# A change to a kernel

A Trainium2 kernel in raw Bass. Each change is traced through the code before it is run; then its result is given, and at the end why.

## The inputs

From the reference program:

~~~python
kernel_name = 'mk_prb_d2_jaxref_r8_8cc7d2'
~~~

The reference program's inputs, by name, type and shape:

~~~text
L0_attn_x: float32 [8, 512, 128]
L0_attn_W_qkv: float32 [128, 384]
L0_attn_b_qkv: float32 [384]
L0_ffn_sW1: float32 [1, 128, 512]
L0_ffn_sb1: float32 [1, 512]
L0_ffn_sW2: float32 [1, 512, 128]
L0_ffn_sb2: float32 [1, 128]
L0_ffn_rW1: float32 [15, 128, 256]
L0_ffn_rb1: float32 [15, 256]
L0_ffn_rW2: float32 [15, 256, 128]
L0_ffn_rb2: float32 [15, 128]
L0_ffn_gW: float32 [128, 15]
L0_ffn_gb: float32 [15]
L1_attn_norm_w: float32 [128]
L1_attn_norm_b: float32 [128]
L1_attn_in_proj_w: float32 [128, 512]
L1_attn_conv_w: float32 [256, 4]
L1_attn_conv_b: float32 [256]
L1_attn_x_proj_w: float32 [256, 160]
L1_attn_dt_proj_w: float32 [128, 256]
L1_attn_dt_proj_b: float32 [256]
L1_attn_A_log: float32 [256, 16]
L1_attn_D_param: float32 [256]
L1_attn_out_proj_w: float32 [256, 128]
L1_ffn_w_router: float32 [16, 128]
L1_ffn_gate_up_proj: float32 [16, 128, 512]
L1_ffn_down_proj: float32 [16, 256, 128]
L1_ffn_w_gate: float32 [256, 128]
L1_ffn_w_up: float32 [256, 128]
L1_ffn_w_down: float32 [128, 256]
~~~

## The kernel

This version passes the check below. Parts that the changes do not touch are left out, as marked.

~~~python
import concourse.bass as bass
from concourse import mybir
from contextlib import ExitStack, contextmanager
F32 = mybir.dt.float32
BF16 = mybir.dt.bfloat16
I32 = mybir.dt.int32
ALU = mybir.AluOpType
ACT = mybir.ActivationFunctionType
AX = mybir.AxisListType
P = 128
B, L, D = 8, 512, 128
T = L // P
NT = B * T
# ... lines 14 to 21 left out
class Chain:
    def __init__(self, eng, sem, base=0):
        self.eng, self.sem, self.base, self.n = eng, sem, base, 0
# ... lines 25 to 27 left out
    def settle(self):
        self.eng.wait_ge(self.sem, self.base + self.n)
# ... lines 30 to 43 left out
def load_stacks(sp, R, b, u, hf):
    hs, cols = slice(hf * HH, (hf + 1) * HH), slice(hf * HH * L, (hf + 1) * HH * L)
    for name, rows in (("q", Q_ROWS), ("k", K_ROWS)):
        src, dst = R[name + "_dram"].rearrange("b c (p h) t -> b c p (h t)", p=HD), R[name + "s"]
        for lo, hi in ROW_RUNS:
# ... lines 49 to 51 left out
            else:
                part = src[bass.ds(b, 1), c:c + hi - lo, :, cols].rearrange("o c p t -> (o c) p t")
            sp.dma_start(dst[HD * lo:HD * hi, u, hs].rearrange("p h t -> p (h t)"), part).then_inc(R["stacked"][u][hf], 16)
def norm_and_project(nc, ctx, A, R):
    with ExitStack() as own:
        def sb(name, shape, dt):
            return own.enter_context(nc.sbuf_tensor(name, shape, dt))
        def ps(name, shape, dt=F32):
            return own.enter_context(nc.psum_tensor(name, shape, dt))
        def sem(name):
            return nc.alloc_semaphore(name)
# ... lines 63 to 77 stand in the diff
        bv = sb("bv", [P, D], F32)
        gb = sb("gb", [P, E], F32)
        p_T = ps("p_T", [P, L])
        p_q = ps("p_q", [P, L])
        p_k = ps("p_k", [P, L])
        p_v = ps("p_v", [P, T, D])
        p_g = ps("p_g", [P, T, E])
        ident_set = sem("ident_set")
        weights_in = sem("weights_in")
# ... lines 87 to 94 left out
        xn_out, xT_out = [sem(f"xn_out{u}") for u in range(2)], [sem(f"xT_out{u}") for u in range(2)]
        qk_out = [sem(f"qk_out{u}") for u in range(2)]
        x_d = A["x"].rearrange("b (t p) d -> b p t d", p=P)
# ... lines 98 to 104 stand in the diff
                    sp.dma_start(bqk[H * c:H * (c + 1), n:n + 1],
                                 A["bqkv"][n * D:(n + 1) * D].rearrange("(h c) -> c h", c=HD)[c].unsqueeze(1),
                                 allow_slow_non_contiguous=True).then_inc(weights_in, 16)
            sp.dma_start(bv[:], A["bqkv"][2 * D:3 * D].partition_broadcast(P)).then_inc(weights_in, 16)
            sp.dma_start(gb[:], A["gb"].partition_broadcast(P)).then_inc(weights_in, 16)
            def load_x(b, u, first):
                if not first:
                    sp.wait_ge(summed, b - 1)
                sp.dma_start(x_t[:, u], x_d[bass.ds(b, 1)].rearrange("o p t d -> (o p) t d")).then_inc(x_in[u], 16)
            def copy_xn(b, u):
                sp.wait_ge(xn_done, b + 1)
                sp.dma_start(R["xn"][:, bass.ds(b * T, T), :], xn_t[:, u]).then_inc(xn_out[u], 16)
                sp.wait_ge(T_kept, b + 1)
                sp.dma_start(R["xnT"][:, bass.ds(b * L, L)], xT_t[:, u]).then_inc(xT_out[u], 16)
            def store_qk(b, u):
                sp.wait_ge(part3, b + 1)
                for n, dst in ((0, R["q_dram"]), (1, R["k_dram"])):
                    sp.dma_start(dst[bass.ds(b, 1)].rearrange("o c p t -> (o p) c t"), qk_p[:, u, n]).then_inc(qk_out[u], 16)
# ... lines 123 to 143 left out
                sp.wait_ge(xn_out[u], 16 * (B // 2))
                sp.wait_ge(xT_out[u], 16 * (B // 2))
        @block.gpsimd
# ... lines 147 to 152 stand in the diff
            nc.gpsimd.affine_select(out=ident[:], in_=ident[:], compare_op=ALU.not_equal, fill=1.0, base=0,
                                    pattern=[[-1, P]], channel_multiplier=1).then_inc(ident_set, 1)
            for n, stacks in enumerate((R["qs"], R["ks"])):
                nc.gpsimd.memset(stacks[:].bitcast(F32), 0.0).then_inc(stacks_zero, 1)
            pool.wait_ge(weights_in, 16 * (4 + 2 * HD))
            for n in range(2):
                nc.gpsimd.tensor_copy(wqk[:, n].rearrange("k (c h) -> k c h", c=HD),
                                      wqkv[:, n * D:(n + 1) * D].rearrange("k (h c) -> k c h", c=HD)).then_inc(w_turned, 1)
            with pool.Fori(0, B // 2) as i:
                for u in range(2):
                    b = i * 2 + u
                    rows = bass.ds(b * T, T)
# ... lines 165 to 167 left out
                    nc.gpsimd.tensor_tensor(R["acc"][:, rows, :], x_t[:, u], xn_t[:, u], ALU.add).then_inc(summed, 1)
        @block.vector
        def _(dve):
            dve.wait_ge(weights_in, 16 * (4 + 2 * HD))
# ... lines 172 to 194 left out
            def project(b, u):
                dve.wait_ge(vg_done, b + 1)
                nc.vector.tensor_tensor(R["v"][:, bass.ds(b * T, T), :], p_v[:],
                                        bv[:].unsqueeze(1).to_broadcast([P, T, D]), ALU.add).then_inc(vg_kept, 1)
                dve.wait_ge(part1, b + 1)
                nc.vector.tensor_tensor(qk_r[:, u], qk_f[:, u], qk_p[:, u, :, 0], ALU.subtract).then_inc(rest1, 1)
                nc.vector.tensor_tensor(R["logits"][:, bass.ds(b * T, T), :], p_g[:],
                                        gb[:].unsqueeze(1).to_broadcast([P, T, E]), ALU.add).then_inc(vg_kept, 1)
            def third_part(b, u):
                dve.wait_ge(part2, b + 1)
                nc.vector.tensor_tensor(qk_p[:, u, :, 2], qk_r[:, u], qk_p[:, u, :, 1], ALU.subtract).then_inc(part3, 1)
# ... lines 206 to 223 left out
        def _(act):
            act.wait_ge(weights_in, 16 * (4 + 2 * HD))
            def square(b, u):
                act.wait_ge(xc_done, b + 1)
                nc.scalar.activation(sq_t[:, u], xc_t[:, u], ACT.Square).then_inc(sq_done, 1)
# ... lines 229 to 261 left out
        def _(pe):
# ... lines 263 to 265 left out
            def batch(b, u, first):
                pe.wait_ge(xn_done, b + 1)
                for t in range(T):
                    last = nc.tensor.transpose(p_T[:, t * P:(t + 1) * P], xn_t[:, u, t], R["ident"][:])
                last.then_inc(T_done, 1)
                pe.wait_ge(T_kept, b + 1)
                if not first:
                    pe.wait_ge(a_act, b * 2)
                nc.tensor.matmul(p_q[:], wqk[:, 0], xT_t[:, u], start=True, stop=True).then_inc(q_done, 1)
                nc.tensor.matmul(p_k[:], wqk[:, 1], xT_t[:, u], start=True, stop=True).then_inc(k_done, 1)
                if not first:
                    pe.wait_ge(vg_kept, b * 2)
                for t in range(T):
                    nc.tensor.matmul(p_v[:, t], xT_t[:, u, t * P:(t + 1) * P], wqkv[:, 2 * D:3 * D], start=True, stop=True)
                for t in range(T):
                    last = nc.tensor.matmul(p_g[:, t], xT_t[:, u, t * P:(t + 1) * P], gw[:], start=True, stop=True)
                last.then_inc(vg_done, 1)
# ... lines 283 to 287 left out
def attention(nc, ctx, A, R):
    with ExitStack() as own:
        def sb(name, shape, dt):
            return own.enter_context(nc.sbuf_tensor(name, shape, dt))
        def ps(name, shape, dt=F32):
            return own.enter_context(nc.psum_tensor(name, shape, dt))
        def sem(name):
            return nc.alloc_semaphore(name)
# ... lines 296 to 302 left out
        at = sb("at", [P, 2, H, T, HD], F32)
# ... lines 304 to 310 left out
        p_o = ps("p_o", [P, L])
# ... lines 312 to 318 left out
        o_kept, to_done, at_done, added = sem("o_kept"), sem("to_done"), sem("at_done"), sem("added")
# ... lines 320 to 324 left out
        identb_set, scattered, loaded = sem("identb_set"), sem("scattered"), sem("aloaded")
# ... lines 326 to 331 left out
        def _(sp):
# ... lines 333 to 339 left out
            for u in range(2):
                sp.dma_start(ks[SR:MR, u], ones[:].unsqueeze(1).to_broadcast([3, H, L])).then_inc(ones_in, 16)
            for h in range(2):
                place_max(0, 0, h, 1 + h)
            sp.wait_ge(zeros_set, 1)
            for table in (R["atable"], R["btable"]):
                n = table.shape[0] // P
# ... lines 347 to 352 stand in the diff
                sp.wait_ge(at_done, b * 4 + 4)
                sp.dma_start(R["at_dram"][u].rearrange("(h p c) -> p h c", h=H, p=P),
                             at[:, u].rearrange("p h t c -> p h (t c)")).then_inc(at_out, 16)
                sp.wait_ge(at_out, b * 16 + 16)
                sp.dma_start(att[:, u], R["at_dram"][u].rearrange("(t p d) -> p t d", t=T, p=P)).then_inc(at_in, 16)
            def batch(b, u, first=False, maxima=True, stacks=True):
                for hf in range(2):
                    if stacks:
                        sp.wait_ge(pv_done, b * UNITS + (hf + 1) * (UNITS // 2))
                        load_stacks(sp, R, b + 2, u, hf)
                    if maxima:
                        place_max(b + 1, 1 - u, hf, b * 2 + 3 + hf)
                reshape_out(b, u, first)
            for u in range(2):
                batch(u, u, first=True)
            with sp.Fori(1, B // 2 - 1) as i:
                for u in range(2):
# ... lines 370 to 376 stand in the diff
            nc.gpsimd.memset(zeros[:], 0.0).then_inc(zeros_set, 1)
            nc.gpsimd.tensor_copy(R["identb"][:], R["ident"][:]).then_inc(identb_set, 1)
            nc.gpsimd.memset(va[:], 0.0).then_inc(va_zero, 1)
            pool.wait_ge(va_zero, 1)
            nc.gpsimd.memset(va[:, :, :, :, HD], 1.0).then_inc(va_zero, 1)
            def place_v(b, u):
                nc.gpsimd.tensor_copy(va[:, u, :, :, 0:HD],
                                      R["v"][:, bass.ds(b * T, T), :].rearrange("p t (h c) -> p t h c", c=HD)).then_inc(va_set, 1)
            def batch(b, u, more):
                rows = bass.ds(b * T, T)
                pool.wait_ge(at_in, b * 16 + 16)
                nc.gpsimd.tensor_tensor(R["acc"][:, rows, :], R["acc"][:, rows, :], att[:, u], ALU.add).then_inc(added, 1)
                if more:
                    place_v(b + 2, u)
# ... lines 391 to 404 left out
            pool.wait_ge(scattered, 16 * R["aslot"].shape[1] * NT)
        @block.tensor
        def _(pe):
# ... lines 408 to 432 left out
            def products(b, u, w, first):
                g, t = w // T, w % T
                if t == 0 and not (first and g == 0):
                    pe.wait_ge(o_kept, b * 4 + g)
# ... lines 437 to 441 left out
            def turn_out(b, g, more):
                pe.wait_ge(o_kept, b * 4 + g + 1)
# ... lines 444 to 450 left out
                    last = nc.tensor.transpose(p_m[:, t * P:(t + 1) * P], os_t[:, t::T], R["ident"][:])
# ... lines 452 to 511 left out
            def batch(b, first, more=True):
                for w in range(UNITS):
                    for x in range(2):
                        act.wait_ge(st_done, b * (2 * UNITS) + 2 * w + x + 1)
                        if x == 0 and not (first and w < 2):
                            act.wait_ge(pv_done, b * UNITS + w - 1)
                        nc.scalar.activation(pr[:, w % 2, 2 * x:2 * x + 2], p_st[:, x], ACT.Exp).then_inc(exp_done, 1)
                    if w == 0 and not first:
                        keep_out(b - 1, 3)
                    elif w % T == 0 and w > 0:
                        keep_out(b, w // T - 1, first and w == T)
                    if w == 1:
                        keep_max(b, 1)
                    if w == UNITS // 2 + 4 and more:
                        keep_max(b + 1, 0)
# ... lines 527 to 593 left out
def most_tiles(rows, experts):
    return rows // P - 1 + experts
def route(nc, R, tag, w, E, K, TILES, logits=None, shared=None):
    gate, slot, chosen, owner = R[tag + "gate"], R[tag + "slot"], R[tag + "chosen"], R[tag + "owner"]
    with ExitStack() as own:
        def sb(name, shape, dt=F32):
            return own.enter_context(nc.sbuf_tensor(tag + name, shape, dt))
        def sem(name):
# ... lines 602 to 608 stand in the diff
        is_max = sb("is_max", [P, NT, E])
        key = sb("key", [P, NT, E])
        first_key = sb("first_key", [P, NT])
        pick = sb("pick", [P, K, NT, E])
        picked = sb("picked", [P, E, NT], BF16)
        total = sb("total", [P, E, NT])
        reset = sb("reset", [P, E, NT])
        run = sb("run", [P, E, NT])
        over = t_rows
        tiles = sb("tiles", [P, E])
        cum = sb("cum", [P, E])
        base = sb("base", [P, E])
        place = total
        prod = key
        slot_f = sb("slot_f", [P, K, NT])
        owner_f = sb("owner_f", [P, TILES])
        p_rank = own.enter_context(nc.psum_tensor(tag + "p_rank", [P, E, NT], F32))
        p_total = own.enter_context(nc.psum_tensor(tag + "p_total", [P, E, NT], F32))
        tables, chain, picked_set, counted = sem("tables"), sem("chain"), sem("picked_set"), sem("counted")
# ... lines 628 to 637 left out
        def _(act):
            if logits is not None:
                act.wait_ge(shifted, 1)
                nc.scalar.activation(w, w, ACT.Exp).then_inc(expd, 1)
                shared.act(act)
        @block.gpsimd
        def _(pool):
            exact = dict(allow_small_or_imprecise_dtypes=True)
            nc.gpsimd.iota(e_no[:], [[0, NT], [1, E]], base=0, channel_multiplier=0, **exact).then_inc(tables, 1)
            nc.gpsimd.memset(ones[:], 1.0).then_inc(tables, 1)
            nc.gpsimd.memset(reset[:], 1.0).then_inc(tables, 1)
            pool.wait_ge(tables, 3)
            nc.gpsimd.memset(reset[:, :, 0], 0.0).then_inc(tables, 1)
# ... lines 651 to 657 stand in the diff
        def _(pe):
            def count():
                pe.wait_ge(tables, 7)
# ... lines 661 to 663 left out
            if shared is None:
# ... lines 665 to 675 left out
        def _(dve):
            steps = Chain(dve, chain)
            def step(ins):
                steps.add(ins)
                steps.settle()
            def by_row(x):
                return x.unsqueeze(2).to_broadcast([P, NT, E])
            tt, stt = nc.vector.tensor_tensor, nc.vector.scalar_tensor_tensor
            if logits is not None:
                step(nc.vector.tensor_reduce(top[:, 0], logits, AX.X, ALU.max))
                tt(w, logits, by_row(top[:, 0]), ALU.subtract).then_inc(shifted, 1)
# ... lines 687 to 690 left out
            dve.wait_ge(tables, 7)
# ... lines 692 to 708 left out
            step(tt(over[:], run[:, :, NT - 1:NT].to_broadcast([P, E, NT]), t_rows[:], ALU.is_gt))
            step(nc.vector.tensor_reduce(tiles[:], over[:], AX.X, ALU.add))
            step(nc.vector.tensor_tensor_scan(cum[:], ones[:, 0:E], tiles[:], 0.0, ALU.mult, ALU.add))
            step(tt(base[:], cum[:], tiles[:], ALU.subtract))
            step(tt(place[:], run[:], total[:], ALU.subtract))
            step(tt(place[:], place[:], p_rank[:], ALU.add))
            step(stt(out=place[:], in0=base[:].unsqueeze(2).to_broadcast([P, E, NT]), scalar=float(P), in1=place[:],
                     op0=ALU.mult, op1=ALU.add))
            for k in range(K):
# ... lines 718 to 725 stand in the diff
GROUP = 4
def whole(tiles):
    return -(-tiles // GROUP) * GROUP
PER_LOAD = 4
def load_first(sp, R, tag, w1_d, loaded):
    sp.dma_start(R[tag + "w1"][:], w1_d.rearrange("e p f -> p e f")).then_inc(loaded, 16)
def load_second(sp, R, tag, w2_d, loaded):
    E, C = w2_d.shape[0], w2_d.shape[1] // P
    starts = range(0, E, PER_LOAD)
    for lo in starts:
        hi = min(lo + PER_LOAD, E)
# ... lines 737 to 743 stand in the diff
    CF = W2.shape[1] // E
    owner = R[tag + "owner"]
    GROUPS = TILES // GROUP
    with ExitStack() as own:
        def sb(name, shape, dt=F32):
            return own.enter_context(nc.sbuf_tensor(tag + name, shape, dt))
        def sem(name):
            return nc.alloc_semaphore(tag + name)
# ... lines 752 to 755 left out
        b1 = None if gated else sb("b1t", [P, 3, GROUP, CF])
        hid = sb("hid", [P, 2, GROUP, CF, P])
        sil = sb("sil", [P, GROUP, CF, P]) if gated else None
        y = sb("y", [P, 3, GROUP, D])
        p_x = own.enter_context(nc.psum_tensor(tag + "p_x", [P, GROUP * P], F32))
        p_h = [own.enter_context(nc.psum_tensor(tag + f"p_h{n}", [P, 4, P], F32)) for n in range(GROUP)]
# ... lines 762 to 768 stand in the diff
        t_out = table_out.rearrange("(j p) d -> p j d", p=P)
        block = own.enter_context(nc.Block())
        def all_groups(eng, group, lo=0, hi=GROUPS):
            loops = hi // 6
            for g in range(lo, 6):
                group(g, g, 0, True)
            if loops > 1:
                with eng.Fori(1, loops) as i:
# ... lines 777 to 781 left out
        def _(sp):
            def load(g, u, i, first):
                if not (first and u < 3):
                    sp.wait_ge(x_turned, g - 2)
                sp.dma_start(xs[:, u % 3], t_in[:, bass.ds(g * GROUP, GROUP), :]).then_inc(group_in[u % 3], 16)
            def store(g, u, i, first):
                sp.wait_ge(y_kept, g + 1)
                sp.dma_start(t_out[:, bass.ds(g * GROUP, GROUP), :], y[:, u % 3]).then_inc(group_out[u % 3], 16)
            def both(g, u, i, first):
# ... lines 791 to 798 stand in the diff
            for n in range(3):
                sp.wait_ge(group_out[n], 16 * len(range(n, GROUPS, 3)))
        @block.tensor
        def _(pe):
# ... lines 803 to 807 left out
                    last = nc.tensor.transpose(p_x[:, n * P:(n + 1) * P], xs[:, u % 3, n], R["ident"][:])
# ... lines 809 to 819 left out
            def product(g, u, n, first):
                pe.wait_ge(hid_done, g * GROUP + n + 1)
                pe.wait_ge(w2_kept, (g * GROUP + n + 1) * (1 if gated else 2))
# ... lines 823 to 843 left out
        def _(act):
# ... lines 845 to 854 left out
            def group(g, u, i, first):
# ... lines 856 to 859 left out
                for n in range(GROUP):
                    act.wait_ge(h_done, g * GROUP + n + 1)
                    if gated:
                        if not (first and u == 0):
                            act.wait_ge(hid_done, g * GROUP + n - GROUP + 1)
                        nc.scalar.activation(sil[:, n], p_h[n][:, 0:CF], ACT.Silu).then_inc(sil_done, 1)
                    else:
# ... lines 867 to 869 left out
                        for c in range(CF):
                            last = nc.scalar.activation(hid[:, u % 2, n, c], p_h[n][:, c], ACT.Gelu,
# ... lines 872 to 874 left out
            all_groups(act, group)
            g = GROUPS
            keep_y(g - 2, (g - 2) % 6, (g - 2) // 6, False)
# ... lines 878 to 885 stand in the diff
                nc.vector.tensor_copy(w1[:, n], W1[:, bass.ds(e, 1), :]).then_inc(w1_kept, 1)
                if n == 0 and not (first and u < 3):
                    dve.wait_ge(y_done, g - 2)
                if not gated:
                    nc.vector.tensor_copy(b1[:, u % 3, n], R["b1T"][:, bass.ds(e * CF, CF)]).then_inc(w2_kept, 1)
                nc.vector.tensor_copy(w2[:, u % 3, n], W2[:, bass.ds(e * CF, CF), :]).then_inc(w2_kept, 1)
            def hide(g, u, n, first):
# ... lines 893 to 895 left out
                nc.vector.tensor_tensor(hid[:, u % 2, n], sil[:, n], p_h[n][:, CF:C1], ALU.mult).then_inc(hid_done, 1)
            def group(g, u, i, first):
                _, e = nc.values_load_multi_w_load_instructions(
                    owner[0:1, bass.ds(g * GROUP, GROUP)], engines=[dve.engine], min_val=0, max_val=E - 1)
                for n in range(GROUP):
                    if gated and not (first and u == 0):
# ... lines 902 to 904 left out
            if gated:
                for n in range(GROUP):
                    hide(GROUPS - 1, (GROUPS - 1) % 6, n, False)
def load_shared_expert(sp, A, R, E):
# ... lines 909 to 918 stand in the diff
            return own.enter_context(nc.sbuf_tensor("s_" + name, shape, dt))
# ... lines 920 to 944 stand in the diff
        for c in range(CS):
            if not (first and c < 2):
                pe.wait_ge(self.hs_done, b * CS + c - 1)
            nc.tensor.matmul(self.p_h[:, c % 2], R["sw1"][:, c * P:(c + 1) * P], R["xnT"][:, bass.ds(b * L, L)],
                             start=True, stop=True).then_inc(self.h_done, 1)
        pe.wait_ge(self.hs_done, b * CS + CS)
        if not first:
            pe.wait_ge(self.o_kept, b)
        for t in range(T):
            for c in range(CS):
                last = nc.tensor.matmul(self.p_o[:, t], self.hs(u, c)[:, t * P:(t + 1) * P], R["sw2"][:, c],
                                        start=c == 0, stop=c == CS - 1)
# ... lines 957 to 978 stand in the diff
        def keep_out(b, u, first):
            act.wait_ge(self.o_done, b + 1)
            if not first:
                act.wait_ge(self.o_added, b - 1)
            nc.scalar.activation(self.kept[:, u], self.p_o[:], ACT.Copy).then_inc(self.o_kept, 1)
        act.wait_ge(self.b_turned, 1)
        nc.scalar.activation(R["b1T"][:], self.p_g[:, 0:R["b1rows"].shape[0]], ACT.Copy).then_inc(self.b_kept, 1)
        act.wait_ge(self.b_kept, 1)
        def batch(b, u, first):
            for c in range(CS):
                act.wait_ge(self.h_done, b * CS + c + 1)
                if c == 0 and not first:
                    act.wait_ge(self.o_done, b - 1)
                nc.scalar.activation(self.hs(u, c), self.p_h[:, c % 2], ACT.Gelu,
                                     bias=R["b1T"][:, S0 + c:S0 + c + 1]).then_inc(self.hs_done, 1)
            keep_out(b, u, first)
        for u in range(2):
            batch(u, u, True)
        with act.Fori(1, B // 2) as i:
            for u in range(2):
# ... lines 999 to 1004 stand in the diff
                rows = R["acc"][:, bass.ds(b * T, T), :]
                pool.wait_ge(self.o_kept, b + 1)
# ... lines 1007 to 1036 stand in the diff
    steps.add(nc.vector.tensor_reduce(stat[:, 1], src, AX.X, ALU.add))
    steps.settle()
    steps.add(nc.vector.tensor_scalar(stat[:, 0], stat[:, 1], 1.0 / D, None, ALU.mult))
# ... lines 1040 to 1044 left out
    steps.add(nc.vector.tensor_reduce(stat[:, 2], sq, AX.X, ALU.add))
# ... lines 1046 to 1054 left out
def norm_and_mix(nc, ctx, A, R):
    E = A["w_router"].shape[0]
    with ExitStack() as own:
        def sb(name, shape, dt=F32):
            return own.enter_context(nc.sbuf_tensor("m_" + name, shape, dt))
        def sem(name):
            return nc.alloc_semaphore("m_" + name)
# ... lines 1062 to 1083 left out
        p_g = own.enter_context(nc.psum_tensor("m_p_g", [P, T, E], F32))
# ... lines 1085 to 1088 left out
        x_turned, xT_kept, h_turned, hT_kept, g_done, g_kept, c_done, c_kept, summed = (
            sem("x_turned"), sem("xT_kept"), sem("h_turned"), sem("hT_kept"), sem("g_done"), sem("g_kept"), sem("c_done"), sem("c_kept"), sem("summed"))
# ... lines 1091 to 1093 left out
        def _(sp):
            sp.dma_start(inw[:], A["in_proj_w"]).then_inc(w_in, 16)
            sp.dma_start(taps[:], A["conv_w"].partition_broadcast(P)).then_inc(w_in, 16)
            for c in range(NC):
                sp.dma_start(convb[:, c:c + 1], A["conv_b"][c * P:(c + 1) * P].unsqueeze(1)).then_inc(w_in, 16)
# ... lines 1099 to 1102 left out
            def copy_xn(b, u):
                sp.wait_ge(xn_done, b + 1)
                sp.dma_start(R["xn"][:, bass.ds(b * T, T), :], xn_t[:, u]).then_inc(xn_out[u], 16)
                sp.wait_ge(xT_kept, b + 1)
                sp.dma_start(R["xnT"][:, bass.ds(b * L, L)], xT_t[:, u]).then_inc(xT_out[u], 16)
# ... lines 1108 to 1115 left out
        def _(pool):
# ... lines 1117 to 1121 left out
            for b in range(B):
                u, rows = b % 2, slice(b * T, (b + 1) * T)
# ... lines 1124 to 1133 left out
                nc.gpsimd.tensor_tensor(R["acc"][:, rows, :], xs[:, u], xn_t[:, u], ALU.add).then_inc(summed, 1)
# ... lines 1135 to 1200 left out
            nc.tensor.transpose(p_g[:].rearrange("p t e -> p (t e)")[:, 0:E], rrows[:], R["ident"][0:E, 0:E]).then_inc(r_turned, 1)
# ... lines 1202 to 1209 left out
                    last = nc.tensor.transpose(p_T[:, 0, t * P:(t + 1) * P], xn_t[:, u, t], R["ident"][:])
# ... lines 1211 to 1215 left out
                    last = nc.tensor.transpose(p_T[:, 1, t * P:(t + 1) * P], h_t[:, u, t], R["ident"][:])
# ... lines 1217 to 1243 left out
            def batch(b, u, i, first):
                act.wait_ge(x_turned, b + 1)
                if not first:
                    act.wait_ge(xT_out[u], i * 16)
                    act.wait_ge(g_done, b - 1)
                nc.scalar.activation(xT_t[:, u], p_T[:, 0], ACT.Copy).then_inc(xT_kept, 1)
                act.wait_ge(h_turned, b + 1)
                if not first:
                    act.wait_ge(c_done, b * 4 - 4)
                nc.scalar.activation(hT_t[:, u, TAPS - 1:], p_T[:, 1], ACT.Copy).then_inc(hT_kept, 1)
                for c in range(4):
                    act.wait_ge(c_done, b * 4 + c + 1)
                    if c < NC:
                        nc.scalar.activation(R["u"][:, c, bass.ds(b * L, L)], p_c[:, c], ACT.Silu, bias=convb[:, c:c + 1]).then_inc(c_kept, 1)
                    else:
                        nc.scalar.activation(R["g"][:, c - NC, bass.ds(b * L, L)], p_c[:, c], ACT.Silu).then_inc(c_kept, 1)
# ... lines 1260 to 1264 left out
def step_sizes(nc, ctx, A, R):
    with ExitStack() as own:
        def sb(name, shape, dt=F32):
            return own.enter_context(nc.sbuf_tensor("d_" + name, shape, dt))
        def sem(name):
            return nc.alloc_semaphore("d_" + name)
# ... lines 1271 to 1276 left out
        first = sb("first", [3 * BC, L], BF16)
# ... lines 1278 to 1349 left out
            def batch(b, is_first):
                act.wait_ge(z_done, b + 1)
                if not is_first:
                    act.wait_ge(d_done, b)
                for c in range(NC):
                    last = nc.scalar.activation(z_abs[:, c], p_z[:, c], ACT.Abs, bias=dtb[:, c:c + 1])
                last.then_inc(z_read, 1)
                act.wait_ge(z_read, b + 1)
                nc.scalar.activation(z_exp[:], z_abs[:], ACT.Exp, scale=-1.0).then_inc(z_chain, 1)
                act.wait_ge(z_chain, b + 1)
                nc.scalar.activation(z_ln[:], z_exp[:], ACT.Ln, bias=1.0).then_inc(ln_done, 1)
# ... lines 1361 to 1367 left out
        def _(dve):
# ... lines 1369 to 1393 left out
            def add_experts(i, u):
                dve.wait_ge(arrived[u], i * (16 * T) + 16 * T)
                rows = R["acc"][:, bass.ds((i * 2 + u) * T, T), :]
# ... lines 1397 to 1405 left out
def state_space(nc, ctx, A, R):
    with ExitStack() as own:
        def sb(name, shape, dt=F32):
            return own.enter_context(nc.sbuf_tensor("y_" + name, shape, dt))
        def sem(name):
            return nc.alloc_semaphore("y_" + name)
# ... lines 1412 to 1425 left out
        p_o = own.enter_context(nc.psum_tensor("y_p_o", [P, T, D], F32))
# ... lines 1427 to 1443 left out
            def batch(b, u, first):
                pool.wait_ge(du_done, b + 1)
                for n in range(NS):
                    pool.wait_ge(b_kept, b * NS + n + 1)
                    for c in range(NC):
                        if on_pool(n, c):
                            if not (first and n < 2):
                                pool.wait_ge(h_done, b * NS * NC + (n - 2) * NC + c + 1)
                            nc.gpsimd.tensor_tensor(dbu[:, n % 2, c], du[:, u, c], bs[:, n % 2], ALU.mult).then_inc(dbu_done, 1)
# ... lines 1453 to 1474 left out
                    nc.tensor.matmul(p_y[:, c], R["ident"][:], hc[:, n % 2, c], start=n == 0, stop=n == NS - 1).then_inc(y_sum, 1)
# ... lines 1476 to 1483 left out
            def batch(b, u, first, before=True, after=True):
                for n in range(NS):
                    if n + 1 < NS:
                        spread_b(b, n + 1, first)
                    elif after:
                        spread_b(b + 1, 0, False)
                    spread_c(b, n, first)
                    if n >= 2:
                        gather(b, n - 2, first)
                    elif before:
                        gather(b - 1, NS - 2 + n, False)
                    if n == 5 and before:
                        project(b - 1, 1 - u, isinstance(b, int) and b == 1)
# ... lines 1497 to 1508 left out
        def _(act):
            def step(b, u):
                nc.scalar.activation(dl[:, u], R["delta"][:, :, bass.ds(b * L, L)], ACT.Copy).then_inc(dl_done, 1)
            def batch(b, u, first, after=True):
                for n in range(NS):
                    act.wait_ge(b_done, b * NS + n + 1)
                    if not (first and n < 2):
                        act.wait_ge(dbu_done, b * N_POOL + pool_before(n - 2))
                    nc.scalar.activation(bs[:, n % 2], p_b[:, n % 2], ACT.Copy).then_inc(b_kept, 1)
                    if n == 0:
                        act.wait_ge(dl_done, b + 1)
                    for c in range(NC):
                        if not (first and n < 2):
                            act.wait_ge(h_done, b * NS * NC + (n - 2) * NC + c + 1)
                        nc.scalar.activation(da[:, n % 2, c], dl[:, u, c], ACT.Exp,
                                             scale=R["A_neg"][:, c, n:n + 1]).then_inc(da_done, 1)
                    if n == 8 and after:
                        if not first:
                            act.wait_ge(da_done, b * NS * NC)
                        step(b + 1, 1 - u)
# ... lines 1529 to 1537 left out
        def _(dve):
# ... lines 1539 to 1575 left out
            def add_out(b):
                rows = R["acc"][:, bass.ds(b * T, T), :]
                dve.wait_ge(o_done, b + 1)
                nc.vector.tensor_tensor(rows, rows, p_o[:], ALU.add).then_inc(o_added, 1)
            def batch(b, u, first, before=True, after=True):
                for n in range(NS):
                    if n == 2 and before:
                        gate(b - 1, 1 - u)
                    scan(b, u, n, first)
                    if n > 0:
                        times_c(b, n - 1, first)
                    elif before:
                        times_c(b - 1, NS - 1, False)
                    if n == 8 and before:
                        add_out(b - 1)
                    if n == 10 and after:
                        step_times_u(b + 1, 1 - u, first)
# ... lines 1593 to 1603 left out
def shared_raw(A, R):
    CF = A["w_gate"].shape[0] // P
# ... lines 1606 to 1611 left out
def shared_gated(nc, ctx, A, R):
    F = A["w_gate"].shape[0]
    CF = F // P
    with ExitStack() as own:
        def sb(name, shape, dt=F32):
            return own.enter_context(nc.sbuf_tensor("v_" + name, shape, dt))
        def sem(name):
            return nc.alloc_semaphore("v_" + name)
# ... lines 1620 to 1625 left out
        p_h = own.enter_context(nc.psum_tensor("v_p_h", [P, 2, CF, L], F32))
        p_o = own.enter_context(nc.psum_tensor("v_p_o", [P, 2, T, D], F32))
        w_turned, w_kept, gate_done, up_done, sil_done, hid_done, o_done, o_added = (
            sem(n) for n in ("w_turned", "w_kept", "gate_done", "up_done", "sil_done", "hid_done", "o_done", "o_added"))
        scored, scaled, scattered, loaded = sem("scored"), sem("scaled"), sem("scattered"), sem("bloaded")
# ... lines 1631 to 1649 left out
                    last = nc.tensor.transpose(p_w[:, 0, c], raw[:, m, c], R["ident"][:])
# ... lines 1651 to 1658 left out
                        last = nc.tensor.matmul(p_h[:, m, c], wT[:, m, c], R["xnT"][:, tok], start=True, stop=True)
# ... lines 1660 to 1682 left out
        def _(act):
            nc.scalar.activation(score[:], R["bgate"][:, 0], ACT.Sigmoid).then_inc(scored, 1)
            def batch(b, first):
                act.wait_ge(gate_done, b + 1)
                if not first:
                    act.wait_ge(hid_done, b)
                nc.scalar.activation(sil[:], p_h[:, 0], ACT.Silu).then_inc(sil_done, 1)
# ... lines 1690 to 1693 left out
        def _(dve):
# ... lines 1695 to 1700 left out
            def hide(b, u, first):
# ... lines 1702 to 1705 left out
                nc.vector.tensor_tensor(hid[:, u], sil[:], p_h[:, 1], ALU.mult).then_inc(hid_done, 1)
            def add_out(b, u):
                dve.wait_ge(o_done, b + 1)
                rows = R["acc"][:, bass.ds(b * T, T), :]
                nc.vector.tensor_tensor(rows, rows, p_o[:, u], ALU.add).then_inc(o_added, 1)
# ... lines 1711 to 1718 left out
def store_acc(nc, ctx, R, out):
    with ExitStack() as own:
        stored = nc.alloc_semaphore("stored")
        block = own.enter_context(nc.Block())
        @block.sync
        def _(sp):
            sp.dma_start(out.rearrange("b (t p) d -> p (b t) d", p=P), R["acc"][:]).then_inc(stored, 16)
# ... lines 1726 to 1728 left out
    before = nc.snapshot_sems()
# ... lines 1730 to 1732 left out
def two_layers(nc, A, out):
    E0, K0, E1 = A["gW"].shape[1], 3, A["w_router"].shape[0]
    tiles0, tiles1 = whole(most_tiles(K0 * B * L, E0)), whole(most_tiles(B * L, E1))
    CF0, CS = A["rb1"].shape[1] // P, A["sb1"].shape[1] // P
    def dram(name, shape, dt=F32):
        return nc.dram_tensor(name, shape, dt).ap()
    with ExitStack() as ctx:
        R = {}
        def keep(scope, name, shape, dt=F32, tag="sb"):
            R[name] = scope.enter_context(nc.sbuf_tensor(name + "_" + tag, shape, dt))
        keep(ctx, "ident", [P, P])
        keep(ctx, "identb", [P, P], BF16)
        keep(ctx, "acc", [P, NT, D])
        for tag, E, K, tiles in (("a", E0, K0, tiles0), ("b", E1, 1, tiles1)):
            keep(ctx, tag + "gate", [P, K, NT])
            keep(ctx, tag + "slot", [P, K, NT], I32)
            keep(ctx, tag + "chosen", [P, NT, E])
            keep(ctx, tag + "owner", [P, tiles], I32)
            R[tag + "table"] = dram(tag + "_table", [tiles * P, D])
            R[tag + "answers"] = dram(tag + "_answers", [tiles * P, D])
        R["q_dram"], R["k_dram"] = dram("q_parts", [B, 3, P, L], BF16), dram("k_parts", [B, 3, P, L], BF16)
# ... lines 1754 to 1782 stand in the diff
            keep(states, "dpar", [P, NC])
            keep(states, "u", [P, NC, B * L])
            keep(states, "g", [P, NC, B * L])
            keep(states, "A_log", [P, NC, NS])
            keep(states, "A_neg", [P, NC, NS])
            with ExitStack() as experts:
                keep(experts, "bw1", [P, E1, A["gate_up"].shape[2]])
                keep(experts, "bw2", [P, E1 * A["down"].shape[1] // P, D])
                with ExitStack() as rows:
# ... lines 1792 to 1831 left out
~~~

## The check

Each version is built for the chip and then run in the instruction-level simulator with its race detector on. The run must end, and the outputs must be finite and agree with the reference within bounds. A version can fail by a data race, a semaphore race, a deadlock, NaN or inf, wrong values, a read of memory that it has not written, or a refusal by the build. The simulator fills memory that was never written with NaN and refuses most reads of bytes that still belong to an earlier tile.

## Change 1, to the kernel above

~~~diff
--- before.py
+++ after.py
@@ -63,15 +63,15 @@
         E = A["gW"].shape[1]
         x_t = sb("x_t", [P, 2, T, D], F32)
         xc_t = sb("xc_t", [P, 2, T, D], F32)
-        sq_t = sb("sq_t", [P, 2, T, D], F32)
         xn_t = sb("xn_t", [P, 2, T, D], F32)
         xT_t = sb("xT_t", [P, 2, L], F32)
         stat = sb("stat", [P, 2, 4, T], F32)
         minus_half = sb("minus_half", [P, T], F32)
-        qk_f = R["aw1"][:].rearrange("p e f -> p (e f)")[:, 0:4 * L].rearrange("p (u n t) -> p u n t", u=2, n=2)
-        qk_r = sb("qk_r", [P, 2, 2, L], F32)
+        qk_f, qk_r = (R[w][:].rearrange("p e f -> p (e f)")[:, 0:4 * L].rearrange("p (u n t) -> p u n t", u=2, n=2)
+                      for w in ("aw1", "aw2"))
+        sq_t = R["aw1"][:].rearrange("p e f -> p (e f)")[:, 4 * L:6 * L].rearrange("p (u t d) -> p u t d", u=2, t=T)
         qk_p = sb("qk_p", [P, 2, 2, 3, L], BF16)
-        wqkv = sb("wqkv", [P, 3 * D], F32)
+        wqkv = R["aw2"][:].rearrange("p e f -> p (e f)")[:, 4 * L:4 * L + 3 * D]
         wqk = sb("wqk", [P, 2, D], F32)
         gw = sb("gw", [P, E], F32)
         bqk = sb("bqk", [P, 2], F32)
@@ -98,7 +98,7 @@
         block = own.enter_context(nc.Block())
         @block.sync
         def _(sp):
-            sp.dma_start(wqkv[:], A["Wqkv"]).then_inc(weights_in, 16)
+            sp.dma_start(wqkv, A["Wqkv"]).then_inc(weights_in, 16)
             sp.dma_start(gw[:], A["gW"]).then_inc(weights_in, 16)
             for n in range(2):
                 for c in range(HD):
@@ -147,6 +147,7 @@
         def _(pool):
             ident = R["ident"]
             nc.gpsimd.memset(minus_half[:], -0.5).then_inc(half_set, 1)
+            nc.gpsimd.memset(R["b2"][:], 0.0).then_inc(R["b2_zero"], 1)
             pool.wait_ge(half_set, 1)
             nc.gpsimd.memset(ident[:], 0.0).then_inc(ident_set, 1)
             pool.wait_ge(ident_set, 1)
@@ -347,6 +348,7 @@
                 sp.dma_start(table.rearrange("(p a) d -> p a d", p=P),
                              zeros[:].unsqueeze(1).to_broadcast([P, n, D])).then_inc(cleared, 16)
             load_first(sp, R, "a", A["rW1"], loaded)
+            weight_loads = 1 + load_second(sp, R, "a", A["rW2"], loaded)
             def reshape_out(b, u, first):
                 if not first:
                     sp.wait_ge(added, b - 1)
@@ -370,7 +372,7 @@
                     batch(i * 2 + u, u)
             batch(B - 2, 0, stacks=False)
             batch(B - 1, 1, maxima=False, stacks=False)
-            sp.wait_ge(loaded, 16)
+            sp.wait_ge(loaded, 16 * weight_loads)
         @block.gpsimd
         def _(pool):
             nc.gpsimd.memset(ones[:], 1.0).then_inc(ones_set, 1)
@@ -602,7 +604,10 @@
             return nc.alloc_semaphore(tag + name)
         e_no = sb("e_no", [P, NT, E])
         t_rows = sb("t_rows", [P, E, NT])
-        tile_no = sb("tile_no", [P, TILES, E])
+        if shared is None:
+            tile_no = sb("tile_no", [P, TILES, E])[:]
+        else:
+            tile_no = R["aw2"][:].rearrange("p e f -> p (e f)")[:, 4 * L:4 * L + TILES * E].rearrange("p (j e) -> p j e", e=E)
         below = sb("below", [P, P], BF16)
         ones = sb("ones", [P, P], BF16)
         left = sb("left", [P, NT, E])
@@ -651,7 +656,7 @@
             nc.gpsimd.affine_select(out=below[:], in_=ones[:], compare_op=ALU.is_gt, fill=0.0, base=0,
                                     pattern=[[1, P]], channel_multiplier=-1).then_inc(tables, 1)
             nc.gpsimd.iota(t_rows[:], [[0, E], [P, NT]], base=0, channel_multiplier=0, **exact).then_inc(tables, 1)
-            nc.gpsimd.iota(tile_no[:], [[1, TILES], [0, E]], base=0, channel_multiplier=0, **exact).then_inc(tables, 1)
+            nc.gpsimd.iota(tile_no, [[1, TILES], [0, E]], base=0, channel_multiplier=0, **exact).then_inc(tables, 1)
             if shared is not None:
                 shared.pool(pool)
         @block.tensor
@@ -718,8 +723,8 @@
                 step(tt(prod[:], pick[:, k], place[:].rearrange("p e t -> p t e"), ALU.mult))
                 step(nc.vector.tensor_reduce(slot_f[:, k], prod[:], AX.X, ALU.add))
             step(nc.vector.tensor_copy(slot[:], slot_f[:]))
-            step(tt(tile_no[:], tile_no[:], cum[:].unsqueeze(1).to_broadcast([P, TILES, E]), ALU.is_ge))
-            step(nc.vector.tensor_reduce(owner_f[:], tile_no[:], AX.X, ALU.add))
+            step(tt(tile_no, tile_no, cum[:].unsqueeze(1).to_broadcast([P, TILES, E]), ALU.is_ge))
+            step(nc.vector.tensor_reduce(owner_f[:], tile_no, AX.X, ALU.add))
             step(nc.vector.tensor_scalar(owner[:], owner_f[:], float(E - 1), None, ALU.min))
             if shared is not None:
                 shared.gates(dve)
@@ -737,7 +742,7 @@
         sp.dma_start(R[tag + "w2"][:, lo * C:hi * C],
                      w2_d[lo:hi].rearrange("e (c p) d -> p (e c) d", p=P)).then_inc(loaded, 16)
     return len(starts)
-def expert_tiles(nc, R, tag, TILES, E, table_in, table_out, gated, w2_d=None):
+def expert_tiles(nc, R, tag, TILES, E, table_in, table_out, gated):
     W1, W2 = R[tag + "w1"], R[tag + "w2"]
     N1 = W1.shape[2]
     C1 = N1 // P
@@ -762,7 +767,6 @@
         p_y = [own.enter_context(nc.psum_tensor(tag + f"p_y{n}", [P, GROUP, D], F32)) for n in range(2)]
         group_in = [sem(f"group_in{n}") for n in range(3)]
         group_out = [sem(f"group_out{n}") for n in range(3)]
-        w2_in = sem("w2_in")
         x_turned, x_kept, w1_kept, w2_kept, h_done, sil_done, hid_done, y_done, y_kept = (
             sem(n) for n in ("x_turned", "x_kept", "w1_kept", "w2_kept", "h_done", "sil_done", "hid_done", "y_done", "y_kept"))
         t_in = table_in.rearrange("(j p) d -> p j d", p=P)
@@ -791,8 +795,6 @@
                 load(g, u, i, first)
                 if not (first and u < 4):
                     store(g - 4, u - 4, i, first)
-            if w2_d is not None:
-                load_second(sp, R, tag, w2_d, w2_in)
             all_groups(sp, both)
             for g in range(GROUPS - 4, GROUPS):
                 store(g, g % 3, 0, False)
@@ -878,8 +880,6 @@
             keep_y(g - 1, (g - 1) % 6, (g - 1) // 6, False)
         @block.vector
         def _(dve):
-            if w2_d is not None:
-                dve.wait_ge(w2_in, 16 * len(range(0, E, PER_LOAD)))
             def copy_weights(g, u, n, e, first):
                 if not (first and u == 0):
                     dve.wait_ge(h_done, g * GROUP + n - GROUP + 1)
@@ -909,10 +909,14 @@
     E2 = R["b1rows"].shape[0] - A["sb1"].shape[1] // P
     sp.dma_start(R["b1rows"][0:E2], A["rb1"].rearrange("e (c p) -> (e c) p", p=P)).then_inc(R["biases_in"], 16)
     sp.dma_start(R["b1rows"][E2:], A["sb1"].rearrange("o (c p) -> (o c) p", p=P)).then_inc(R["biases_in"], 16)
-    sp.dma_start(R["b2"][0:E], A["rb2"]).then_inc(R["biases_in"], 16)
-    sp.dma_start(R["b2"][E:E + 1], A["sb2"]).then_inc(R["biases_in"], 16)
+    sp.wait_ge(R["b2_zero"], 1)
+    for q in range(T):
+        lo = q * QUARTER
+        sp.dma_start(R["b2"][lo:lo + E], A["rb2"]).then_inc(R["biases_in"], 16)
+        sp.dma_start(R["b2"][lo + E:lo + E + 1], A["sb2"]).then_inc(R["biases_in"], 16)
     sp.dma_start(R["sw1"][:], A["sW1"].rearrange("o p f -> (o p) f")).then_inc(R["biases_in"], 16)
     sp.dma_start(R["sw2"][:], A["sW2"].rearrange("o (c p) d -> (o p) c d", p=P)).then_inc(R["biases_in"], 16)
+QUARTER = 32
 class SharedExpert:
     def __init__(self, nc, own, A, R, E):
         def sb(name, shape, dt=F32):
@@ -920,25 +924,24 @@
         def ps(name, shape):
             return own.enter_context(nc.psum_tensor("s_" + name, shape, F32))
         self.nc, self.R, self.E, self.CS = nc, R, E, R["sw2"].shape[1]
-        place = R["aw1"][:].rearrange("p e f -> p (e f)")[:, 0:self.CS * L - L].rearrange("p (c t) -> p c t", t=L)
-        self.hs_low, self.hs_last, self.hs_odd = place, sb("hs_last", [P, L]), sb("hs_odd", [P, self.CS, L])
-        self.kept = sb("kept", [P, 2, T, D])
-        self.gs = sb("gs", [P, T, E + 1])
-        self.gT = sb("gT", [E + 1, L])
+        place1, place2 = (R[w][:].rearrange("p e f -> p (e f)") for w in ("aw1", "aw2"))
+        self.hs_most = place1[:, 0:(2 * self.CS - 1) * L].rearrange("p (c t) -> p c t", t=L)
+        self.hs_last = sb("hs_last", [P, L])
+        self.kept = place2[:, 0:2 * L].rearrange("p (u t d) -> p u t d", u=2, t=T)
+        self.gT = place2[:, 2 * L:4 * L].rearrange("p (b t) -> p b t", t=P)
         self.p_h = ps("p_h", [P, 2, L])
         self.p_o = ps("p_o", [P, T, D])
         self.p_g = ps("p_g", [P, L])
         (self.b_turned, self.b_kept, self.h_done, self.hs_done, self.o_done, self.o_kept, self.o_added,
-         self.gates_set, self.gs_done, self.g_turned, self.g_kept, self.g_out, self.g_added) = (
+         self.gates_set, self.g_turned, self.g_kept, self.g_out, self.g_added) = (
             nc.alloc_semaphore("s_" + n) for n in ("b_turned", "b_kept", "h_done", "hs_done", "o_done", "o_kept", "o_added",
-                                                   "gates_set", "gs_done", "g_turned", "g_kept", "g_out", "g_added"))
+                                                   "gates_set", "g_turned", "g_kept", "g_out", "g_added"))
     def hs(self, u, c):
-        if u:
-            return self.hs_odd[:, c]
-        return self.hs_low[:, c] if c < self.CS - 1 else self.hs_last[:]
+        n = u * self.CS + c
+        return self.hs_most[:, n] if n < 2 * self.CS - 1 else self.hs_last[:]
     def turn_biases(self, pe):
         n = self.R["b1rows"].shape[0]
-        pe.wait_ge(self.R["biases_in"], 16 * 6)
+        pe.wait_ge(self.R["biases_in"], 16 * (4 + 2 * T))
         self.nc.tensor.transpose(self.p_g[:, 0:n], self.R["b1rows"][:], self.R["ident"][0:n, 0:n]).then_inc(self.b_turned, 1)
     def products(self, pe, b, u, first):
         nc, R, CS = self.nc, self.R, self.CS
@@ -957,22 +960,27 @@
         last.then_inc(self.o_done, 1)
     def biases(self, pe):
         nc, R = self.nc, self.R
-        def batch(b, first):
-            pe.wait_ge(self.gs_done, b + 1)
+        pe.wait_ge(self.gates_set, 3)
+        pe.wait_ge(self.hs_done, B * self.CS)
+        for b in range(B):
+            last = nc.tensor.transpose(self.p_h[:, b // T, (b % T) * P:(b % T + 1) * P],
+                                       R["gates"][:, b * T:(b + 1) * T].rearrange("p t e -> p (t e)"), R["ident"][:])
+            if b % T == T - 1:
+                last.then_inc(self.g_turned, 1)
+        for b in range(B):
+            if b % T == 0:
+                pe.wait_ge(self.g_kept, b // T + 1)
+            if b >= 2:
+                pe.wait_ge(self.g_added, b - 1)
+            elif b == 0:
+                pe.wait_ge(self.o_kept, B)
             for t in range(T):
-                last = nc.tensor.transpose(self.p_g[0:self.E + 1, t * P:(t + 1) * P], self.gs[:, t], R["ident"][:])
-            last.then_inc(self.g_turned, 1)
-            pe.wait_ge(self.g_kept, b + 1)
-            if first:
-                pe.wait_ge(self.o_kept, B)
-            else:
-                pe.wait_ge(self.g_added, b)
-            for t in range(T):
-                last = nc.tensor.matmul(self.p_o[:, t], self.gT[:, t * P:(t + 1) * P], R["b2"][:], start=True, stop=True)
+                rows = slice(t * QUARTER, (t + 1) * QUARTER)
+                last = nc.tensor.matmul(self.biased(b)[:, t * D:(t + 1) * D], self.gT[rows, b], R["b2"][rows],
+                                        start=True, stop=True, tile_position=(t * QUARTER, 0))
             last.then_inc(self.g_out, 1)
-        batch(0, True)
-        with pe.Fori(1, B) as b:
-            batch(b, False)
+    def biased(self, b):
+        return self.p_g[:] if b % 2 else self.p_o[:].rearrange("p t d -> p (t d)")
     def act(self, act):
         nc, R, CS = self.nc, self.R, self.CS
         S0 = R["b1T"].shape[1] - CS
@@ -999,6 +1007,7 @@
                 batch(i * 2 + u, u, False)
     def pool(self, pool):
         nc, R = self.nc, self.R
+        nc.gpsimd.memset(R["gates"][:], 0.0).then_inc(self.gates_set, 1)
         with pool.Fori(0, B // 2) as i:
             for u in range(2):
                 b = i * 2 + u
@@ -1007,30 +1016,18 @@
                 nc.gpsimd.tensor_tensor(rows, rows, self.kept[:, u], ALU.add).then_inc(self.o_added, 1)
     def gates(self, dve):
         nc, R, E = self.nc, self.R, self.E
+        dve.wait_ge(self.gates_set, 1)
         nc.vector.memset(R["gates"][:, :, E], 1.0).then_inc(self.gates_set, 1)
         nc.vector.tensor_tensor(R["gates"][:, :, 0:E], R["achosen"][:], R["weights"][:], ALU.mult).then_inc(self.gates_set, 1)
-        dve.wait_ge(self.gates_set, 2)
         dve.wait_ge(self.b_kept, 1)
         dve.wait_ge(self.o_added, B)
-        def copy_gates(b, first):
-            if not first:
-                dve.wait_ge(self.g_turned, b)
-            nc.vector.tensor_copy(self.gs[:], R["gates"][:, bass.ds(b * T, T), :]).then_inc(self.gs_done, 1)
-        def batch(b, first, more=True):
-            dve.wait_ge(self.g_turned, b + 1)
-            if not first:
-                dve.wait_ge(self.g_out, b)
-            nc.vector.tensor_copy(self.gT[:], self.p_g[0:E + 1]).then_inc(self.g_kept, 1)
-            if more:
-                copy_gates(b + 1, False)
+        for n in range(B // T):
+            dve.wait_ge(self.g_turned, n + 1)
+            nc.vector.tensor_copy(self.gT[:, n * T:(n + 1) * T].rearrange("p b t -> p (b t)"), self.p_h[:, n]).then_inc(self.g_kept, 1)
+        for b in range(B):
             dve.wait_ge(self.g_out, b + 1)
-            rows = R["acc"][:, bass.ds(b * T, T), :]
-            nc.vector.tensor_tensor(rows, rows, self.p_o[:], ALU.add).then_inc(self.g_added, 1)
-        copy_gates(0, True)
-        batch(0, True)
-        with dve.Fori(1, B - 1) as b:
-            batch(b, False)
-        batch(B - 1, False, more=False)
+            rows = R["acc"][:, b * T:(b + 1) * T].rearrange("p t d -> p (t d)")
+            nc.vector.tensor_tensor(rows, rows, self.biased(b), ALU.add).then_inc(self.g_added, 1)
 def norm_chain(nc, dve, pool_wait, steps, src, xc, sq, stat, out, out_sem, rstd):
     def by_token(x):
         return x.unsqueeze(2).to_broadcast([P, T, D])
@@ -1754,29 +1751,29 @@
         R["at_dram"], R["nm_dram"] = dram("heads_out", [2, L * D]), dram("max_rows", [2, 3 * HH, L], BF16)
         with ExitStack() as first, signals_of_a_part(nc):
             keep(first, "xn", [P, NT, D])
-            keep(first, "xnT", [P, B * L])
-            keep(first, "logits", [P, NT, E0])
-            keep(first, "weights", [P, NT, E0])
             keep(first, "aw1", [P, E0, CF0 * P])
-            keep(first, "gates", [P, NT, E0 + 1])
-            keep(first, "b1rows", [E0 * CF0 + CS, P])
+            keep(first, "aw2", [P, E0 * CF0, D])
             keep(first, "b1T", [P, E0 * CF0 + CS])
-            keep(first, "b2", [E0 + 1, D])
-            keep(first, "sw1", [P, CS * P])
-            keep(first, "sw2", [P, CS, D])
-            R["biases_in"] = nc.alloc_semaphore("biases_in")
             with ExitStack() as heads:
                 keep(heads, "v", [P, NT, D])
                 keep(heads, "qs", [P, 2, H, L], BF16)
                 keep(heads, "ks", [P, 2, H, L], BF16)
                 R["stacked"] = [[nc.alloc_semaphore(f"stacked{u}{h}") for h in range(2)] for u in range(2)]
-                norm_and_project(nc, ctx, A, R)
-                with ExitStack() as beside:
-                    shared = SharedExpert(nc, beside, A, R, E0)
+                with ExitStack() as early:
+                    keep(early, "xnT", [P, B * L])
+                    keep(early, "logits", [P, NT, E0])
+                    keep(early, "weights", [P, NT, E0])
+                    keep(early, "gates", [P, NT, QUARTER])
+                    keep(early, "b1rows", [E0 * CF0 + CS, P])
+                    keep(early, "b2", [P, D])
+                    keep(early, "sw1", [P, CS * P])
+                    keep(early, "sw2", [P, CS, D])
+                    R["biases_in"], R["b2_zero"] = nc.alloc_semaphore("biases_in"), nc.alloc_semaphore("b2_zero")
+                    norm_and_project(nc, ctx, A, R)
+                    shared = SharedExpert(nc, early, A, R, E0)
                     route(nc, R, "a", R["weights"][:], E0, K0, tiles0, logits=R["logits"][:], shared=shared)
                 attention(nc, ctx, A, R)
-            keep(first, "aw2", [P, E0 * CF0, D])
-            expert_tiles(nc, R, "a", tiles0, E0, R["atable"], R["aanswers"], False, A["rW2"])
+            expert_tiles(nc, R, "a", tiles0, E0, R["atable"], R["aanswers"], False)
         with ExitStack() as states:
             R["shared_in"] = nc.alloc_semaphore("shared_in")
             keep(states, "opw", [P, NC, D])
~~~

### Trace

1. Hunks in order.
   - norm_and_project: `sq_t`, `qk_f`, `qk_r` and `wqkv` become views of `aw1` and `aw2`. The `wqkv` DMA target loses its `[:]`.
   - Pool: a memset of `b2` that increments `b2_zero`.
   - attention: `load_second` joins `load_first`, and the last wait becomes `16 * weight_loads`.
   - route: `tile_no` moves into `aw2` when `shared` is given.
   - expert_tiles: `w2_d`, `w2_in` and their wait go.
   - load_shared_expert: four copies of the b2 rows, 32 partitions apart.
   - SharedExpert: `hs_most`, `kept` and `gT` are views. `gs`, `gs_done` and `hs_odd` go.
   - `turn_biases` waits for 16 * (4 + 2T).
   - `biases`: transposes into `p_h`, then matmuls with `tile_position=(t * QUARTER, 0)` into `p_o` or `p_g`.
   - `pool` and `gates`: a memset of `gates`, then new copies and adds.
   - two_layers: scopes move, `gates` is 32 wide, and `b2` has 128 partitions.

2. Do the views in norm_and_project collide? `qk_f` is `aw1` 0:2048 and `sq_t` is `aw1` 2048:3072. `qk_r` is `aw2` 0:2048 and `wqkv` is `aw2` 2048:2432. The ranges are disjoint. Each view has the old tensor's shape, so `sq_t[:, u]` and `wqkv[:, 2 * D:3 * D]` index as before. All writers keep their own names and increments.

3. Do the views collide in route? `kept` is `aw2` 0:1024, `gT` is 1024:2048, and `tile_no` starts at 2048. `hs_most` is in `aw1` alone. With `n = u * CS + c`, u=0 gives 0..CS-1 and u=1 gives CS..2CS-1, with the last one in `hs_last`, so no chunk is shared. The sizes of `aw1` and `aw2` are not formed here; nothing printed contradicts the slices. The SBUF total cannot be formed from the printed lines.

4. Do the weight loads count correctly? `load_first` gives 16 and `load_second` gives 16 * len(starts), and the wait is 16 * (1 + len(starts)). This wait stands at the end of attention's sync stream, before expert_tiles, so the removed `w2_in` wait has a substitute. The loads overwrite views used only in norm_and_project and route, whose blocks come earlier.

5. Do the bias loads count? `b1rows` 2, `b2` 2 * 4 = 8, `sw1` and `sw2` 2: 12 DMAs, 192. The wait is 16 * (4 + 8) = 192. The memset of `b2` precedes the row DMAs through `sp.wait_ge(R["b2_zero"], 1)`. Rows E+1..31 of each quarter hold zeros, so a 32-row contraction reads only written bytes.

6. Are the gates complete before the transposes? Pool memset takes `gates_set` to 1 and the Vector engine waits for 1. Its two writes touch column E and columns 0:E, disjoint, and take the value to 3. TensorE waits for 3. Only Pool can supply the first count, since both Vector increments follow the wait. The removed wait for 2 guarded the old copy to `gs`, which is gone.

7. Is the transposed layout right? For b, input `[P, 4 * 32]` becomes partitions t*32+e and tokens along the free dimension. b=0..3 fill `p_h[:, 0]` columns 0:512, and b=4..7 fill `p_h[:, 1]`. Before this, `hs_done` reaches B * CS, so ScalarE has read `p_h` to the end. `g_turned` goes to 1 after b=3 and 2 after b=7; the Vector copies then use separate banks from TensorE's current writes. `gT[rows, b]` is `[32, 128]`, matching `b2[rows]`.

8. Do the waits of the output loop hold?
   - b=0: `g_kept` >= 1 and `o_kept` >= 8, so `p_o` is free.
   - b=1: `p_g`, whose bias read by ScalarE precedes every hidden activation through `b_kept`, and the `hs_done` wait covers those.
   - b=2: `g_added` >= 1, which frees `p_o`.
   - b=4: `g_kept` >= 2 and `g_added` >= 3, and batch 2 is the third addition.
   - b=7: `g_added` >= 6, batch 5 included.
   
   The Vector adds wait `g_out` for b+1 and follow `o_added` at B. No cycle appears, and between TensorE and Vector each bank is ordered.

9. Are the four matmuls inside one b ordered with one another? The lines are `matmul(self.biased(b)[:, t * D:(t + 1) * D], self.gT[rows, b], R["b2"][rows], ..., tile_position=(t * QUARTER, 0))`. For b=0:
   - t=0 uses row tile 0, partitions 0:32, and writes `p_o` columns 0:128.
   - t=1 uses row tile 32 and writes columns 128:256.
   - t=2 uses row tile 64 and writes columns 256:384.
   - t=3 uses row tile 96 and writes columns 384:512.
   
   512 fp32 is 2048 bytes, exactly one bank. Each output covers all 128 partitions, so all four quadrants are shared. No wait stands between them, and only the last increments `g_out`.

10. Does TensorE's queue order close this? The Trainium skill's page on TensorE says matmuls on different row groups run concurrently, starting about 4 ns apart. They start and complete in program order, but their streams overlap. The PSUM page says different row tiles may not access the same bank at the same time and that software must synchronise them. Two such writes into one bank and quadrant raise the collision error at 4 or more fp32 columns. The outputs here are 128 columns wide. Disjoint columns do not help, because the conflict is by bank and quadrant.

11. Do other trips differ? b=1 uses `p_g`, also a single bank of 512 fp32, with the same four row tiles. b=7 is the same. The old code used one contraction from partition 0 per t, so its four matmuls did not come from different row tiles. `start=True` on each also clears the bank's bits, but nothing accumulates, so that part is harmless.

12. Weighing: the aliases, counts and cross-engine waits close on the printed lines, while sizes and unprinted uses of the moved buffers stay unresolved. The open conflict is step 9, present in every b of a static loop and first met at b=0, t=1. The forecast is a PSUM bank conflict between matmuls of different row tiles. The remaining doubt is whether the detector models concurrency inside TensorE; if it does not, the arithmetic itself comes out right.

Verdict before the run: it fails with a data race (chance of passing: 42 in 100).

### Result

The version failed with a data race.

~~~text
PsumBankConflict: PSUM bank conflict (core 0): PE WRITE(s_p_o) and the earlier PE WRITE(s_p_o) both use PSUM bank 2, partitions 0-31, and nothing orders them: the earlier instruction is PE instruction #284 and engine PE is only synchronized with PE instructions through #279. PSUM collision: two Tensor Engine matmuls from different row tiles (stationary operands at SBUF partitions 0 and 32, tiling mode 32x128) write the same PSUM bank quadrant (partitions 0-127 and 0-127) without ordering. The PE array runs different row tiles of one tiling mode concurrently; on trn2 this is NRT error 1004 (PSUM_COLLISION) at 4 or more fp32 columns per matmul and silently wrong sums at 1-2 columns.
Prior Instruction I-1062 :  PE Matmult wait:S[s_o_kept]>=8 out=[dt.float32@s_p_o_set:[[512, 128], [1, 128]]] in=[dt.float32@b2_sb_set:[[128, 32], [1, 128]], dt.float32@aw2_sb_set+1024:[[3840, 32], [1, 128]]] start_tensor_calc=True stop_tensor_calc=True tile_size=(32, 128) tile_position=(0, 0) 
Current Instruction I-1063 :  PE Matmult out=[dt.float32@s_p_o_set+128:[[512, 128], [1, 128]]] in=[dt.float32@b2_sb_set+4096:[[128, 32], [1, 128]], dt.float32@aw2_sb_set+123904:[[3840, 32], [1, 128]]] start_tensor_calc=True stop_tensor_calc=True tile_size=(32, 128) tile_position=(32, 0) 
~~~

## Trying a fix

Steps 9 and 10 found it: I-1062 is b=0, t=0 at tile (0, 0), I-1063 is t=1 at (32, 0), both in `s_p_o`, bank 2. TensorE's synchronization reaches only #279, short of #284. Each product needs a completion count that its successor awaits, for `p_g` too.

~~~diff
--- before.py
+++ after.py
@@ -977,7 +977,8 @@
             for t in range(T):
                 rows = slice(t * QUARTER, (t + 1) * QUARTER)
-                last = nc.tensor.matmul(self.biased(b)[:, t * D:(t + 1) * D], self.gT[rows, b], R["b2"][rows],
-                                        start=True, stop=True, tile_position=(t * QUARTER, 0))
-            last.then_inc(self.g_out, 1)
+                if b + t > 0:
+                    pe.wait_ge(self.g_out, b * T + t)
+                nc.tensor.matmul(self.biased(b)[:, t * D:(t + 1) * D], self.gT[rows, b], R["b2"][rows],
+                                 start=True, stop=True, tile_position=(t * QUARTER, 0)).then_inc(self.g_out, 1)
     def biased(self, b):
         return self.p_g[:] if b % 2 else self.p_o[:].rearrange("p t d -> p (t d)")
@@ -1026,5 +1027,5 @@
             nc.vector.tensor_copy(self.gT[:, n * T:(n + 1) * T].rearrange("p b t -> p (b t)"), self.p_h[:, n]).then_inc(self.g_kept, 1)
         for b in range(B):
-            dve.wait_ge(self.g_out, b + 1)
+            dve.wait_ge(self.g_out, (b + 1) * T)
             rows = R["acc"][:, b * T:(b + 1) * T].rearrange("p t d -> p (t d)")
             nc.vector.tensor_tensor(rows, rows, self.biased(b), ALU.add).then_inc(self.g_added, 1)
~~~

Each product now waits for the completion of all earlier ones, so no two row tiles are in flight together in `p_o` or `p_g`. `g_out` reaches 32, and the addition of batch b waits for 4 * (b + 1), which needs nothing later, so no cycle arises. No buffer grows. The remaining risk is a second fault behind the first, in the later additions or in attention's early weight loads; the printed counts make it unlikely. Chance of passing: 88 in 100.

The patched version passed the check.

The pass confirms that completion waits between the products clear the conflict in both banks; the patched version was not run on a chip. The patch cures the fault and keeps the views, quarters and early loads. It gives up the overlap of the four row tiles. Its seven waits at t = 0 for b of 1 and up are more order than needed, since batch b - 1 writes the other bank. No run tested them alone.

## Why change 1 failed

The deciding rule is on the Trainium skill's PSUM page: different row tiles may not access one PSUM bank at the same time, and software must synchronise them. Before the change each product contracted E + 1 partitions from 0, so all shared a row tile and queue order was enough.

A chip would be harmed too. The PSUM page reports error 1004 for two row tiles in one bank and quadrant at 4 or more fp32 columns, and these writes have 128.

The trace in hindsight. The forecast was right. Steps 9 and 10 decided it. Step 12's doubt, "whether the detector models concurrency inside TensorE", is settled: it does.

One detail of step 1 is false: `qk_f` does not become a view, since the removed line already took it from `aw1`. This does not touch the forecast.

Step 3 did not form the sizes of `aw1` and `aw2`. The message prints a row of 3840 elements for `aw2`, so `wqkv`, ending at 2432, fits. The patched version keeps these views, the three-count `gates_set` wait and the `g_added` waits, so what steps 2 to 8 examine met no failure there.

To carry over. When one matmul is split into matmuls on different row tiles, check that no two unordered ones write the same PSUM bank and quadrant; disjoint columns and TensorE's queue order do not separate them.
